# A change to a kernel

A Trainium2 kernel in raw Bass. Each change is traced through the code before it is run; then its result is given, and at the end why.

## The inputs

From the reference program:

~~~python
kernel_name = 'mk_prb_d2_jaxref_r8_f4cc2d'
~~~

The reference program's inputs, by name, type and shape:

~~~text
L0_attn_hidden_states: float32 [1, 1024, 512]
L0_attn_q_a_w: float32 [512, 192]
L0_attn_q_a_norm_w: float32 [192]
L0_attn_q_b_w: float32 [192, 6144]
L0_attn_kv_a_w: float32 [512, 128]
L0_attn_kv_a_norm_w: float32 [64]
L0_attn_kv_b_w: float32 [64, 8192]
L0_attn_o_w: float32 [4096, 512]
L0_attn_idx_wq_w: float32 [512, 2048]
L0_attn_idx_wk_w: float32 [512, 128]
L0_attn_idx_weights_w: float32 [512, 16]
L0_ffn_w1: float32 [1376, 512]
L0_ffn_w3: float32 [1376, 512]
L0_ffn_w2: float32 [512, 1376]
L0_ffn_lora_A1: float32 [16, 512]
L0_ffn_lora_B1: float32 [1376, 16]
L0_ffn_lora_A3: float32 [16, 512]
L0_ffn_lora_B3: float32 [1376, 16]
L0_ffn_lora_A2: float32 [16, 1376]
L0_ffn_lora_B2: float32 [512, 16]
L1_attn_Wq: float32 [512, 512]
L1_attn_Wkv: float32 [512, 256]
L1_attn_Wo: float32 [512, 512]
L1_attn_bo: float32 [512]
L1_ffn_inter_w: float32 [512, 2048]
L1_ffn_inter_b: float32 [2048]
L1_ffn_output_w: float32 [2048, 512]
L1_ffn_output_b: float32 [512]
~~~

## The kernel

This version passes the check below. Parts that the changes do not touch are left out, as marked.

~~~python
from contextlib import ExitStack
import numpy as np
import concourse.bass as bass
from concourse import mybir
F32 = mybir.dt.float32
F32R = mybir.dt.float32r
BF16 = mybir.dt.bfloat16
ALU = mybir.AluOpType
ACT = mybir.ActivationFunctionType
AX_X = mybir.AxisListType.X
P = 128
S = 1024
D = 512
ST = S // P
DT = D // P
# ... lines 16 to 19 left out
NOPE, ROPE, VD = 128, 64, 128
QKD = NOPE + ROPE
QR, KVR = 192, 64
QLOAD = ((0, 0, 0, P), (1, 0, P, QR), (1, QR - P, P, QR))
IH, ID, TOPK = 16, 128, 128
LAT = QR + KVR + ROPE + ID + IH
# ... lines 26 to 32 left out
START = 1
TAKEN = -3.0e38
MASK_OFF = [P * t * (t + 1) // 2 for t in range(ST + 1)]
def f32(ap):
    return ap.bitcast(F32)
# ... lines 38 to 80 left out
INDEX_AND_NETWORK += names("f0_", "zero b2_in b2_turned b2_high b2_low wf_done wh_done wl_done a2_high a2_low folded2 "
# ... lines 82 to 84 left out
ATTENTION0 += names("lq_", "raw_in tab_in wh_done wl_done q_mm q_evac add_done qh_done q_lo_done")
ATTENTION0 += names("oq_", "", raw_in_=4)
TO_QUERIES = names("oq_", "x_done stat var_done std_done rstd_done xn_done turned xh_done xl_done wh_done wl_done done "
# ... lines 88 to 110 left out
def mm3(pe, out, left, right, start, stop):
    (lh, ll), (rh, rl) = left, right
    pe.matmul(out, lh, rh, start=start, stop=False, skip_group_check=True)
    pe.matmul(out, lh, rl, start=False, stop=False, skip_group_check=True)
    return pe.matmul(out, ll, rh, start=False, stop=stop, skip_group_check=True)
# ... lines 116 to 118 left out
def opening(nc, ce, later, ix, ps, ident, ident_d, strip, strip_d, x, x_dram, q_b_w, kv_b_w, o_w, wabs_d, wvo_d, idx, xnh, xnl,
# ... lines 120 to 126 left out
    with ExitStack() as st:
# ... lines 128 to 133 left out
        w = cf.sb("op_w", [P, DT, LAT])
        wh = cf.sb("op_wh", [P, DT, LAT], F32R)
        wl = cf.sb("op_wl", [P, DT, LAT], F32R)
        qn = cf.sb("op_qn", [P, QR])
        kvn = cf.sb("op_kvn", [P, KVR])
        rope = cf.sb("op_rope", [P, ST, 2, ROPE // 2])
        rot = cf.sb("op_rot", [P, 4, ST, ROPE // 2])
        stats = cf.sb("op_stats", [P, ST, 6])
        mv = cf.sb("op_mv", [P, ST, 2])
        std = cf.sb("op_std", [P, ST])
        rstd = cf.sb("op_rstd", [P, ST])
        ss = cf.sb("op_ss", [P, 2, ST])
        rs = cf.sb("op_rs", [P, 2, ST])
        wabs = cf.sb("op_wabs", [P, NS, 2, 2, P])
        wvo = cf.sb("op_wvo", [P, NS, D])
        lat = x.rearrange("p t n -> p (t n)")[:, 0:ST * LAT].rearrange("p (t n) -> p t n", t=ST)
        sq = idx[:, 0:ST * 2 * P].rearrange("p (t n) -> p t n", t=ST)
        ql = sq
        kc = idx[:, ST * 2 * P:ST * 3 * P].rearrange("p (t n) -> p t n", t=ST)
        names = ("ident_in", "strip_in", "w_in", "c_in", "stat", "var_done", "std_done", "rstd_done", "xn_done", "x_turned",
                 "xh_done", "xl_done", "wh_done", "wl_done", "w_turned", "wT_done", "folded", "abs_done", "vo_done",
                 "pe_copied", "latted", "lat_done", "dve_step", "ss_done", "rms_done", "tok_done", "turned", "hi_done",
                 "lo_done", "vh_done")
        (ident_in, strip_in, w_in, c_in, stat, var_done, std_done, rstd_done, xn_done, x_turned, xh_done, xl_done, wh_done,
         wl_done, w_turned, wT_done, folded, abs_done, vo_done, pe_copied, latted, lat_done, dve_step, ss_done, rms_done,
         tok_done, turned, hi_done, lo_done, vh_done) = (ce.sem("op_" + n) for n in names)
        x_in = ce.sems("op_x_in", ST)
        raw_in, abs_out, vo_out = (ce.sems("op_" + n, NS) for n in ("raw_in", "abs_out", "vo_out"))
        wo_in = ce.sems("op_wo_in", NO)
        wq_v = q_b_w.rearrange("c (j m) -> j c m", m=2 * QKD)
        wkv_v = kv_b_w.rearrange("p (j a n) -> j a p n", a=2, n=NOPE + VD)
        wo_v = o_w.rearrange("(j a p) n -> j p a n", a=2, p=VD)
        bank_t, bank_tkv, bank_abs, bank_vo = 0, 1, 2, 3
        ce.begin()
        with nc.Block() as block:
            @block.sync
            def _(sp):
                def load(j):
                    s = j % NS
                    if j >= NS:
                        sp.wait_ge(w_turned, START + 2 * (j - NS) + 2)
                        sp.wait_ge(pe_copied, START + j - NS + 1)
                    for k, at, r0, r1 in QLOAD:
                        sp.dma_start(wq[at:at + r1 - r0, s, k], wq_v[j][r0:r1, :]).then_inc(raw_in[s], 16)
                    for a in range(2):
                        sp.dma_start(wkv[64 * a:64 * a + 64, s], wkv_v[j][a]).then_inc(raw_in[s], 16)
# ... lines 180 to 190 stand in the diff
                sp.dma_start(qn[:, :], qn_w.partition_broadcast(P)).then_inc(c_in, 16)
                sp.dma_start(kvn[:, :], kvn_w.partition_broadcast(P)).then_inc(c_in, 16)
                sp.dma_start(rope[:, :, :, :], rope_t.rearrange("(t p) e n -> p t e n", p=P)).then_inc(c_in, 16)
                load(2)
                for a in range(2):
                    for k in range(DT):
                        sp.dma_start(ix["w"][:, a, k], ix["w_v"][0][:, a, k]).then_inc(ix["raw_in"][a], 16)
                for j in range(3, NP):
                    load(j)
                sp.dma_start(strip[:, :], strip_d).then_inc(strip_in, 16)
                ix["landed"] = [(strip_in, 16)] + [(out[k], n * len(range(k, NP, NS)))
                                                   for out, n in ((abs_out, 16), (vo_out, 16)) for k in range(NS)]
            @block.tensor
            def _(pe):
                def turn_x(t):
                    pe.wait_ge(xn_done, START + t + 1)
                    if t >= 4:
                        pe.wait_ge(xl_done, START + t - 3)
                    for k in range(DT):
                        ins = pe.transpose(ps[:, 4 + t % 4, k * P:(k + 1) * P], x[:, t, k * P:(k + 1) * P], ident[:, :])
                    ins.then_inc(x_turned, 1)
                def turn_w(j):
                    s = j % NS
                    pe.wait_ge(raw_in[s], START + 80 * (j // NS + 1))
                    if j:
                        pe.wait_ge(wT_done, START + 2 * j)
                    for a in range(2):
                        for k in range(2):
                            at = a * PAIR + k * P
                            ins = pe.transpose(ps[:, bank_t, at:at + P], wq[:, s, k, a * QKD:a * QKD + NOPE], ident[:, :])
                    ins.then_inc(w_turned, 1)
                    pe.transpose(ps[:, bank_tkv, 0:P], wkv[:, s, 0:NOPE], ident[:, :])
                    pe.transpose(ps[:, bank_tkv, P:2 * P], wkv[:, s, NOPE:], ident[:, :]).then_inc(w_turned, 1)
                def fold(j):
                    s = j % NS
                    pe.wait_ge(wT_done, START + 2 * j + 2)
                    if j:
                        pe.wait_ge(abs_done, START + j)
                        pe.wait_ge(vo_done, START + j)
                    for a in range(2):
                        for k in range(2):
                            at = (2 * k + a) * 64
                            pe.matmul(ps[:, bank_abs, at:at + 64], wTq[:, s, a, k * P:k * P + P],
                                      wTkv[:, s, 0, a * 64:a * 64 + 64], start=True, stop=True)
                    pe.wait_ge(wo_in[j % NO], START + 16 * (j // NO + 1))
                    for a in range(2):
                        ins = pe.matmul(ps[64 * a:64 * a + 64, bank_vo, :], wTkv[:, s, 1, a * 64:a * 64 + 64],
# ... lines 238 to 250 stand in the diff
                def turn(t):
                    if t == 0:
                        pe.wait_ge(tok_done, START + 1)
                    if t >= 2:
                        pe.wait_ge(lo_done, START + t - 1)
                    b = 4 + t % 2
                    pe.transpose(ps[:, b, 0:P], kc[:, t], ident[:, :])
                    pe.transpose(ps[:, b, P:2 * P], lat[:, t, C_IK:C_IK + ID], ident[:, :])
                    for k in range(2):
# ... lines 260 to 268 stand in the diff
                    nonlocal piece
                    for _ in range(n):
                        index_queries(pe, ps, ix, xnh, xnl, 0, piece)
# ... lines 272 to 278 stand in the diff
                    if j == 4:
                        pe.wait_ge(ix["wl_done"], START + 1)
                        pe.wait_ge(lat_done, START + ST)
                        first_queries(PIECES[0])
                turn(0)
                turn(1)
                fold(NP - 1)
                for t in range(2, ST, 2):
                    turn(t)
                    turn(t + 1)
                    if t < ST - 2:
                        first_queries(PIECES[t // 2])
            @block.scalar
            def _(act):
                def root(g):
                    act.wait_ge(var_done, START + g + 1)
                    mine = std[:, g * GR:g * GR + GR]
                    act.activation(mine, mine, ACT.Sqrt).then_inc(std_done, 1)
                def bring_x(t):
                    act.wait_ge(x_turned, START + t + 1)
                    act.copy(xnh[:, :, t * P:(t + 1) * P], bank4(ps, 4 + t % 4)).then_inc(xh_done, 1)
                def bring_w(j):
                    s = j % NS
                    if j >= NS:
                        act.wait_ge(folded, START + j - NS + 1)
                    act.wait_ge(w_turned, START + 2 * j + 1)
                    act.copy(wTq[:, s].rearrange("p a n -> p (a n)"), ps[:, bank_t, 0:2 * PAIR]).then_inc(wT_done, 1)
                    act.wait_ge(w_turned, START + 2 * j + 2)
                    act.copy(wTkv[:, s].rearrange("p e n -> p (e n)"), ps[:, bank_tkv, 0:2 * P]).then_inc(wT_done, 1)
                def take(j):
                    s = j % NS
                    act.wait_ge(folded, START + j + 1)
                    if j >= NS:
                        act.wait_ge(abs_out[s], START + 16 * (j // NS))
                        act.wait_ge(vo_out[s], START + 16 * (j // NS))
                    act.copy(wabs[:, s, :, :, 0:64], ps[:, bank_abs, 0:PAIR].rearrange(
                        "p (k a n) -> p k a n", k=2, a=2)).then_inc(abs_done, 1)
                    act.copy(wvo[:, s], ps[:, bank_vo, :]).then_inc(vo_done, 1)
                def store(j):
                    s = j % NS
                    act.wait_ge(pe_copied, START + j + 1)
                    act.wait_ge(abs_done, START + j + 1)
                    act.dma_start(wabs_d[j], wabs[:, s].rearrange("p k a n -> p (k a n)")).then_inc(abs_out[s], 16)
                    act.wait_ge(vo_done, START + j + 1)
                    act.dma_start(wvo_d[j], wvo[:, s]).then_inc(vo_out[s], 16)
                def bring_lat(t):
                    act.wait_ge(latted, START + t + 1)
                    act.copy(lat[:, t], ps[:, 6 + t % 2, 0:LAT]).then_inc(lat_done, 1)
                def high(t):
                    at = slice(t * P, (t + 1) * P)
                    b = 4 + t % 2
                    act.wait_ge(turned, START + t + 1)
# ... lines 331 to 351 stand in the diff
                    if j in (2, 3):
                        act.wait_ge(ix["raw_in"][j - 2], START + 64)
                        act.copy(ix["wh"][:, j - 2], ix["w"][:, j - 2]).then_inc(ix["wh_done"], 1)
                high(0)
                high(1)
                take(NP - 1)
                store(NP - 1)
                for t in range(2, ST):
                    high(t)
                    if t == 3:
                        act.wait_ge(tok_done, START + 1)
                        act.copy(vst[:, :, :], kc[:, :, 0:KVR]).then_inc(vh_done, 1)
            @block.vector
            def _(dve):
                n = 0
                def step(ins):
                    nonlocal n
                    n += 1
                    ins.then_inc(dve_step, 1)
                    dve.wait_ge(dve_step, START + n)
                for g in range(2):
                    for t in range(g * GR, g * GR + GR):
                        dve.wait_ge(x_in[t], START + 16)
                        dve.bn_stats(stats[:, t], x[:, t]).then_inc(stat, 1)
                    dve.wait_ge(stat, START + (2 * g + 1) * GR)
                    for t in range(g * GR, g * GR + GR):
                        dve.bn_aggr(mv[:, t], stats[:, t]).then_inc(stat, 1)
                    dve.wait_ge(stat, START + (2 * g + 2) * GR)
                    dve.tensor_scalar_add(std[:, g * GR:g * GR + GR], mv[:, g * GR:g * GR + GR, 1], EPS).then_inc(var_done, 1)
                for g in range(2):
                    dve.wait_ge(std_done, START + g + 1)
                    dve.reciprocal(rstd[:, g * GR:g * GR + GR], std[:, g * GR:g * GR + GR]).then_inc(rstd_done, 1)
                    dve.wait_ge(rstd_done, START + g + 1)
                    for t in range(g * GR, g * GR + GR):
                        dve.tensor_scalar(x[:, t], x[:, t], mv[:, t, 0:1], rstd[:, t:t + 1], ALU.subtract,
                                          ALU.mult).then_inc(xn_done, 1)
                for t in range(ST):
                    dve.wait_ge(xh_done, START + t + 1)
                    at = slice(t * P, (t + 1) * P)
                    dve.tensor_tensor(xnl[:, :, at], bank4(ps, 4 + t % 4), f32(xnh[:, :, at]),
                                      ALU.subtract).then_inc(xl_done, 1)
                dve.wait_ge(lat_done, START + ST)
                dve.wait_ge(c_in, START + 48)
                step(dve.tensor_tensor(sq, lat[:, :, 0:QR + KVR], lat[:, :, 0:QR + KVR], ALU.mult))
# ... lines 396 to 399 left out
                pe_pair = lat[:, :, C_PE:C_PE + ROPE].rearrange("p t (n e) -> p t n e", e=2)
                for j, (e, sc) in enumerate(((0, 0), (1, 1), (1, 0), (0, 1))):
                    ins = dve.tensor_tensor(rot[:, j], pe_pair[:, :, :, e], rope[:, :, sc, :], ALU.mult)
                step(ins)
                dve.tensor_tensor(kc[:, :, 64:96], rot[:, 0], rot[:, 1], ALU.subtract)
                dve.tensor_tensor(kc[:, :, 96:128], rot[:, 2], rot[:, 3], ALU.add)
                iw = lat[:, :, C_IW:C_IW + IH]
                dve.tensor_scalar(sg[:, :, :], iw, 0.0, 2.0, ALU.is_ge, ALU.mult)
                step(dve.tensor_scalar(aw[:, :, :], iw, IH ** -0.5 * ID ** -0.5, None, ALU.mult))
                step(dve.tensor_scalar(sg[:, :, :], sg[:, :, :], -1.0, None, ALU.add))
                dve.tensor_tensor(aw[:, :, :], aw[:, :, :], sg[:, :, :], ALU.mult)
                dve.wait_ge(rms_done, START + 1)
                step(dve.reciprocal(rs[:, :, :], ss[:, :, :]))
                for t in range(ST):
                    dve.scalar_tensor_tensor(out=ql[:, t, 0:QR], in0=lat[:, t, 0:QR], scalar=rs[:, 0, t:t + 1],
                                             in1=qn[:, :], op0=ALU.mult, op1=ALU.mult)
                    dve.scalar_tensor_tensor(out=ql[:, t, QR:], in0=lat[:, t, P:QR], scalar=rs[:, 0, t:t + 1],
                                             in1=qn[:, P:], op0=ALU.mult, op1=ALU.mult)
                    ins = dve.scalar_tensor_tensor(out=kc[:, t, 0:KVR], in0=lat[:, t, C_KV:C_KV + KVR],
                                                   scalar=rs[:, 1, t:t + 1], in1=kvn[:, :], op0=ALU.mult, op1=ALU.mult)
                ins.then_inc(tok_done, 1)
                for t in range(ST):
                    at = slice(t * P, (t + 1) * P)
                    b = 4 + t % 2
                    dve.wait_ge(hi_done, START + t + 1)
                    dve.tensor_tensor(kl[:, at], ps[:, b, 0:P], f32(kh[:, at]), ALU.subtract)
                    dve.tensor_tensor(ikl[:, at], ps[:, b, P:2 * P], f32(ikh[:, at]), ALU.subtract)
                    dve.tensor_tensor(xq[:, 2, at], ps[:, b, 2 * P:3 * P], f32(xq[:, 0, at]), ALU.subtract)
                    low = xq[QR - P:, 1, at]
                    dve.tensor_tensor(low, ps[QR - P:, b, 3 * P:], f32(low), ALU.subtract).then_inc(lo_done, 1)
                dve.wait_ge(vh_done, START + 1)
            @block.gpsimd
            def _(pool):
                def copy_rotary(j):
                    s = j % NS
                    pool.wait_ge(raw_in[s], START + 80 * (j // NS + 1))
                    if j >= NS:
                        pool.wait_ge(abs_out[s], START + 16 * (j // NS))
                    for k in range(2):
                        pair = wq[:, s, k].rearrange("p (a m) -> p a m", a=2)[:, :, NOPE:].rearrange(
                            "p a (n e) -> p a e n", e=2)
                        pool.tensor_copy(wabs[:, s, k, :, 64:96], pair[:, :, 0, :])
                        ins = pool.tensor_copy(wabs[:, s, k, :, 96:128], pair[:, :, 1, :])
                    ins.then_inc(pe_copied, 1)
# ... lines 444 to 451 stand in the diff
                        pool.wait_ge(ix["wh_done"], START + j - 2)
                        pool.tensor_tensor(ix["wl"][:, j - 3], ix["w"][:, j - 3], f32(ix["wh"][:, j - 3]),
                                           ALU.subtract).then_inc(ix["wl_done"], 1)
def index_weights(cx, ce, wq_w):
    return dict(w=cx.sb("ix_w", [P, 2, DT, P]), wh=cx.sb("ix_wh", [P, 2, DT, P], F32R),
                wl=cx.sb("ix_wl", [P, 2, DT, P], F32R), raw_in=ce.sems("ix_raw_in", 2), wh_done=ce.sem("ix_wh_done"),
                wl_done=ce.sem("ix_wl_done"), projected=ce.sem("ix_projected"), w_v=wq_w.rearrange("(k p) (j a n) -> j p a k n", p=P, a=2, n=ID))
def index_queries(pe, ps, ix, xnh, xnl, a, piece):
    h, k = divmod(piece, DT)
    at = slice(max(h * HALF, P), (h + 1) * HALF)
    out = ps[:, 6:8, :].rearrange("p b n -> p (b n)")[:, at]
    ins = mm3(pe, out, (ix["wh"][:, a, k], ix["wl"][:, a, k]), (xnh[:, k, at], xnl[:, k, at]), k == 0, k == DT - 1)
    if piece == 2 * DT - 1:
        ins.then_inc(ix["projected"], 1)
F0_CHUNKS = -(-F0 // P)
R3 = 96
MID, LOW = slice(32, 64), slice(64, R3)
COPIES = [slice(32 * r, 32 * r + R0) for r in range(3)]
def f0_size(u):
    return min(P, F0 - P * (u // 2))
def query_memory(c0):
    return dict(wraw=c0.sb("lq_wraw", [P, 4, P]), wsplit=c0.sb("lq_wsplit", [P, 2, D], F32R))
def query_weights(qm):
    def four(t):
        return t.rearrange("p (c b n) -> p c b n", c=2, b=2)
    return qm["wraw"].rearrange("p (c b) n -> p c b n", c=2), four(qm["wsplit"][:, 0]), four(qm["wsplit"][:, 1])
def f0_ahead(ce, qm, x, w1, w3, A1, B1, A3, B3):
    fz = dict(br=qm["wraw"][:, :, 0:R3], a13s=qm["wsplit"][0:R3], bs=ce.sb("f0_bs", [R3, 2, P], F32R),
              bf=qm["wraw"][MID, :, R3:], a13=x[0:R3, 4:6], early=x[:, 6:8], w=(w1, w3), A=(A1, A3), B=(B1, B3))
    for n in ("cleared", "a13_high", "a13_low", "b_turned", "b_high", "b_low", "folded"):
        fz[n] = ce.sem("f0_" + n)
    fz["a13_in"], fz["b_in"], fz["w_in"] = (ce.sems("f0_" + n, k) for n, k in (("a13_in", 2), ("b_in", 4), ("w_in", 4)))
    return fz
def f0_load_w(sp, fz, dst, u):
    k, m = divmod(u, 2)
    n = f0_size(u)
    sp.dma_start(dst[0:n], fz["w"][m][k * P:k * P + n, :]).then_inc(fz["w_in"][u % 4], 16)
def f0_load_b(sp, fz, u):
    k, m = divmod(u, 2)
    n = f0_size(u)
    for r in COPIES:
        sp.dma_start(fz["br"][0:n, u % 4, r], fz["B"][m][k * P:k * P + n, :]).then_inc(fz["b_in"][u % 4], 16)
# ... lines 494 to 510 left out
def f0_low_b(pool, fz, u):
# ... lines 512 to 515 left out
    pool.tensor_tensor(mine, fz["bf"][:, 0:n // rest], f32(mine), ALU.subtract).then_inc(fz["b_low"], 1)
# ... lines 517 to 520 left out
def f0_low_a(pool, fz, m):
    pool.wait_ge(fz["a13_high"], START + m + 1)
    pool.tensor_tensor(fz["a13s"][LOW, m], fz["a13"][LOW, m], f32(fz["a13s"][LOW, m]), ALU.subtract).then_inc(
# ... lines 524 to 533 left out
        ins = pe.matmul(o, fz["a13s"][:, m, j * P:(j + 1) * P], fz["bs"][:, u % 2, 0:n], start=False, stop=True,
                        skip_group_check=True)
    ins.then_inc(fz["folded"], 1)
def index_scores(nc, ps, xnh, xnl, ix, ikh, ikl, aw, sg, idx, ident, q_b_w, kv_b_w, o_w, wabs_d, wvo_d,
                 fz):
    with ExitStack() as st:
        c = Ctx(nc, st)
        w, wh, wl, w_v = ix["w"], ix["wh"], ix["wl"], ix["w_v"]
        raw_in, wh_done, wl_done = ix["raw_in"], ix["wh_done"], ix["wl_done"]
# ... lines 543 to 579 left out
        with nc.Block() as block:
            @block.sync
            def _(sp):
# ... lines 583 to 596 left out
                with sp.Fori(0, NP - 1) as i:
                    for a in range(2):
                        sp.wait_ge(wl_done, START + i * 2 + 2)
# ... lines 600 to 621 left out
            def _(pool):
# ... lines 623 to 633 left out
                with pool.Fori(0, NP - 1) as i:
                    copy_rotary(i)
                    for a in range(2):
                        pool.wait_ge(wh_done, START + i * 2 + a + 3)
                        pool.tensor_tensor(wl[:, a], w[:, a], f32(wh[:, a]), ALU.subtract).then_inc(wl_done, 1)
# ... lines 639 to 645 left out
            def _(pe):
                def project(n, a, piece):
                    if piece == 0:
                        pe.wait_ge(wl_done, START + n + 1)
                    index_queries(pe, ps, ix, xnh, xnl, a, piece)
# ... lines 651 to 660 left out
                def fold(i):
                    pe.wait_ge(fT_done, START + i + 1)
                    for a in range(2):
                        for k in range(2):
                            at = 2 * P + (2 * k + a) * 64
                            pe.matmul(ps[:, 5, at:at + 64], fTq[:, a, k * P:k * P + P], fTkv[:, 0, a * 64:a * 64 + 64],
                                      start=True, stop=True)
                    pe.wait_ge(fo_in, START + i * 16 + 16)
                    for a in range(2):
                        ins = pe.matmul(ps[64 * a:64 * a + 64, 4, :], fTkv[:, 1, a * 64:a * 64 + 64], fo[:, a, :],
                                        start=True, stop=True)
                    ins.then_inc(folded, 1)
                def score(i, a, more):
# ... lines 674 to 677 left out
                    for t in range(FIRST, ST):
# ... lines 679 to 692 left out
                        if (a, t) == (1, 1):
                            fold(i)
# ... lines 695 to 706 left out
            def _(act):
                def split_w(j, a):
                    act.wait_ge(raw_in[a], START + j * 64 + 64)
                    act.copy(wh[:, a], w[:, a]).then_inc(wh_done, 1)
# ... lines 711 to 752 left out
            def _(dve):
                def split_iq(n, a):
                    dve.wait_ge(iqh_done, START + n + 1)
                    dve.tensor_tensor(iql[:, a, FIRST * P:], ps_iq[:, FIRST * P:], f32(iqh[:, a, FIRST * P:]),
                                      ALU.subtract).then_inc(iql_done, 1)
# ... lines 758 to 785 left out
def lora_ffn(nc, tag, ps, ident, xnh, xnl, x, x_dram, fz, w2, A2, B2, beside, qm, qsems, first_weights, table_d, tables, top_done):
# ... lines 787 to 790 left out
    with ExitStack() as st:
# ... lines 792 to 795 left out
        wh = c.sb(tag + "_wh", [P, 4, D], F32R)
        wl = c.sb(tag + "_wl", [P, 4, D], F32R)
# ... lines 798 to 803 left out
        names = ("zero", "b2_in", "b2_turned", "b2_high", "b2_low", "wf_done", "wh_done", "wl_done", "a2_high", "a2_low", "folded2", "w2f_done", "hidden",
                 "h_done", "g_done", "gh_done", "gl_done", "w2h_done", "w2l_done", "used", "summed", "x_in",
                 "x_done")
        (zero, b2_in, b2_turned, b2_high, b2_low, wf_done, wh_done,
         wl_done, a2_high, a2_low, folded2, w2f_done, hidden, h_done, g_done, gh_done, gl_done, w2h_done,
# ... lines 809 to 816 left out
        def late(k):
            if k == 0:
                return (wh[:, 2:4].rearrange("p a n -> p (a n)"), wl[:, 2:4].rearrange("p a n -> p (a n)"), wh[:, 0],
                        wl[:, 0])
            r, at = (k - 1) % 3, slice(k % 2 * D, (k % 2 + 1) * D)
            return xnh[:, r], xnl[:, r], xnh[:, 3, at], xnl[:, 3, at]
        c.begin()
        with nc.Block() as block:
            @block.sync
            def _(sp):
# ... lines 827 to 857 left out
                sp.wait_ge(wl_done, START + NU)
# ... lines 859 to 870 left out
            def _(pe):
                def turn(u):
                    f0_turn(pe, ps, ident, fz, u)
                def fold(u):
                    pe.wait_ge(wf_done, START + u - 1)
                    pe.wait_ge(wh_done, START + u - 1)
                    f0_fold(pe, ps, ident, fz, wr[:, u % 4], u)
# ... lines 878 to 892 left out
                def up(u):
                    k, m = divmod(u, 2)
                    n = size[k]
                    pe.wait_ge(wl_done, START + u + 1)
                    for half in range(2):
# ... lines 898 to 900 left out
                        for j in range(DT):
                            at = slice(j * P, j * P + n)
                            ins = mm3(pe, ps[0:n, 2 * m + half, :], (wh[:, u % 4, at], wl[:, u % 4, at]),
                                      (xnh[:, j, tok], xnl[:, j, tok]), j == 0, j == DT - 1)
# ... lines 905 to 907 left out
                def down(k):
# ... lines 909 to 915 left out
                    for t in range(ST):
                        at = slice(t * P, (t + 1) * P)
                        ins = mm3(pe, ps[:, t, :], (gh[0:n, at], gl[0:n, at]), (w2h[0:n, :], w2l[0:n, :]), k == 0,
# ... lines 919 to 925 left out
                for u in range(NU):
                    if u + AHEAD < NU:
                        fold(u + AHEAD)
# ... lines 929 to 942 left out
            def _(act):
# ... lines 944 to 951 left out
                def bring(u):
                    n = size[u // 2]
                    act.wait_ge(folded, START + u + 1)
                    if u >= 4:
                        act.wait_ge(wl_done, START + u - 3)
                        act.wait_ge(hidden, START + 2 * (u - 3))
                    act.copy(split(wh[:, u % 4])[:, :, 0:n], bank(4 + u % 2)[:, :, 0:n]).then_inc(wh_done, 1)
# ... lines 959 to 975 left out
                def highs(k):
                    n = size[k]
                    gh, gl, w2h, w2l = late(k)
                    if k == 0:
                        act.wait_ge(wl_done, START + NU)
# ... lines 981 to 1012 left out
                for k in range(1, NC):
                    highs(k)
                    if k == 4:
                        act.wait_ge(qsems["raw_in"], START + 16)
                        act.copy(q_wh, wraw).then_inc(qsems["wh_done"], 1)
# ... lines 1018 to 1020 left out
            def _(pool):
                def low(u):
                    n = size[u // 2]
                    pool.wait_ge(wf_done, START + u + 1)
                    pool.wait_ge(wh_done, START + u + 1)
                    pool.tensor_tensor(split(wl[:, u % 4])[:, :, 0:n], split(wf[:, u % 4])[:, :, 0:n],
                                       split(f32(wh[:, u % 4]))[:, :, 0:n], ALU.subtract).then_inc(wl_done, 1)
                def low_b(u):
                    f0_low_b(pool, fz, u)
                def low_a2(k):
                    n = size[k]
                    pool.wait_ge(a2_high, START + k + 1)
                    pool.tensor_tensor(a2s[LOW, k % 2, 0:n], a2r[LOW, k % 2, 0:n], f32(a2s[LOW, k % 2, 0:n]),
                                       ALU.subtract).then_inc(a2_low, 1)
# ... lines 1035 to 1041 left out
                def lows(k):
# ... lines 1043 to 1045 left out
                    pool.tensor_tensor(gl[0:n, :], g[0:n, k], f32(gh[0:n, :]), ALU.subtract).then_inc(gl_done, 1)
                    pool.wait_ge(w2h_done, START + k + 1)
                    pool.tensor_tensor(w2l[0:n, :], w2f[0:n, k], f32(w2h[0:n, :]), ALU.subtract).then_inc(w2l_done, 1)
# ... lines 1049 to 1053 left out
                pool.wait_ge(wl_done, START + 1)
                low(1)
                pool.wait_ge(wl_done, START + 2)
                low_b(3)
                low_a2(0)
                for u in range(NU):
                    if u + AHEAD < NU:
                        low(u + AHEAD)
                        pool.wait_ge(wl_done, START + u + AHEAD + 1)
# ... lines 1063 to 1066 left out
                    if u == 0:
                        pool.wait_ge(b2_high, START + 2)
                        pool.tensor_tensor(b2s[MID], b2f[MID], f32(b2s[MID]), ALU.subtract).then_inc(b2_low, 1)
# ... lines 1070 to 1075 left out
                for k in range(1, NC):
                    lows(k)
                    if k == 4:
                        pool.wait_ge(qsems["wh_done"], START + 1)
                        pool.tensor_tensor(q_wl, wraw, f32(q_wh), ALU.subtract).then_inc(qsems["wl_done"], 1)
# ... lines 1081 to 1295 left out
def latent_queries(nc, ps, ident, xq, wabs_d, qm, qsems, tables):
# ... lines 1297 to 1307 left out
    def make(c, sems):
        wraw, wh, wl = query_weights(qm)
# ... lines 1310 to 1313 left out
        raw_in, tab_in, wh_done, wl_done = (qsems[n] for n in ("raw_in", "tab_in", "wh_done", "wl_done"))
# ... lines 1315 to 1323 left out
        def pe_piece(pe, pair, k):
            _, a, g = pieces[k]
            n = pair * NPC + k
            pe.wait_ge(wl_done, START + pair + 1)
# ... lines 1328 to 1330 left out
            parts = ((wh[:, 0, a], xq[:, 0, at]), (wh[:, 0, a], xq[:, 2, at]), (wl[:, 0, a], xq[:, 0, at]),
                     (wh[:, 1, a], xq[:, 1, at]), (wl[:, 1, a], xq[:, 1, at]))
# ... lines 1333 to 1357 left out
        def pool_low(pool, pair, k):
# ... lines 1359 to 1361 left out
            pool.tensor_tensor(ql[:, a, at], t1[:, g], f32(qh[:, a, at]), ALU.subtract).then_inc(q_lo_done, 1)
        def act_weights(act, pair):
            act.wait_ge(raw_in, START + pair * 16 + 16)
            act.wait_ge(q_mm, START + pair * NPC)
            act.copy(wh, wraw).then_inc(wh_done, 1)
        def pool_weights(pool, pair):
            pool.wait_ge(wh_done, START + pair + 1)
            pool.tensor_tensor(wl, wraw, f32(wh), ALU.subtract).then_inc(wl_done, 1)
# ... lines 1370 to 1423 left out
        def sp_hook(sp, i, left):
            if left > 1:
                sp.wait_ge(wl_done, START + i + 2)
# ... lines 1427 to 1429 left out
        q.update(tables_free=tables_free, ready=ready, pe=pe_hook, dve=dve_hook, act=act_hook, pool=pool_hook, sp=sp_hook, pe_first=pe_first,
                 dve_first=dve_first, act_first=act_first, pool_first=pool_first, sp_first=sp_first)
# ... lines 1432 to 1447 left out
def load_group(sp, qkd, qst, kst, q_in, k_in, g, at=slice(0, S)):
# ... lines 1449 to 1464 left out
def outputs_to_queries(nc, c, ps, ident, x, ctx_d, wvo_d, raw_in, xnh, xnl, wq, wkv, qkd, v32, ctxn, raw, sums, qst, kst, q_in,
# ... lines 1466 to 1471 left out
    NW = D + 2 * KD
# ... lines 1473 to 1492 left out
    with ExitStack() as st:
# ... lines 1494 to 1496 left out
        wh = [t[:, k] for t in (ahead["h"], ahead["l"], wh_more) for k in range(2)]
        wl = cf.sb("oq_wl", [P, DT, NW], F32R)
# ... lines 1499 to 1510 left out
        names = ("x_done", "stat", "var_done", "std_done", "rstd_done", "xn_done", "turned", "xh_done", "xl_done",
                 "wh_done", "wl_done", "done", "hi_done", "lo_done", "ones_done", "formed")
        (x_done, stat, var_done, std_done, rstd_done, xn_done, turned, xh_done, xl_done, wh_done, wl_done, done,
# ... lines 1514 to 1521 left out
        with nc.Block() as block:
            @block.sync
            def _(sp):
                def load_block(n):
                    m = BLOCKS[n]
                    if n >= 2:
                        sp.wait_ge(wl_done, START + n - 1)
# ... lines 1529 to 1560 left out
            def _(pool):
                def low_block(n):
                    pool.wait_ge(wh_done, START + n + 1)
                    at = slice(BLOCKS[n] * P, (BLOCKS[n] + 1) * P)
                    pool.tensor_tensor(wl[:, :, at], w[:, n % 2], f32(wh[BLOCKS[n]]), ALU.subtract).then_inc(wl_done, 1)
                for half, k, s, u in steps:
                    pool.wait_ge(split_done[s], START + u + 1)
                    pool.tensor_tensor(ol_w[:, s], wr[:, s], f32(oh_w[:, s]), ALU.subtract).then_inc(wvl_done[s], 1)
# ... lines 1569 to 1579 left out
            def _(act):
# ... lines 1581 to 1584 left out
                def high_x(t):
                    act.wait_ge(turned, START + t + 1)
                    act.copy(xnh[:, :, t * P:(t + 1) * P], bank4(ps, t)).then_inc(xh_done, 1)
                def high_block(n):
                    act.wait_ge(w_in[n % 2], START + LANDED[n])
                    act.copy(wh[BLOCKS[n]], w[:, n % 2]).then_inc(wh_done, 1)
# ... lines 1591 to 1625 left out
            def _(dve):
# ... lines 1627 to 1643 left out
                def normal(t):
                    if t >= 4:
                        dve.wait_ge(turned, START + t - 3)
                    dve.tensor_scalar(norm[t % 4], x[:, t], mv[:, t, 0:1], rstd[:, t:t + 1], ALU.subtract,
                                      ALU.mult).then_inc(xn_done, 1)
                def low_x(t):
                    dve.wait_ge(xh_done, START + t + 1)
                    at = slice(t * P, (t + 1) * P)
                    dve.tensor_tensor(xnl[:, :, at], bank4(ps, t), f32(xnh[:, :, at]), ALU.subtract).then_inc(xl_done, 1)
# ... lines 1653 to 1661 left out
                def low(n):
# ... lines 1663 to 1665 left out
                    dve.tensor_tensor(ol[:, m, at], ps[:, n % 4, :], f32(oh[:, m, at]), ALU.subtract).then_inc(lo_done, 1)
                for half, k, s, u in steps:
                    dve.wait_ge(split_done[s], START + u + 1)
                    dve.tensor_tensor(cl[:, s], cr[:, s], f32(ch[:, s]), ALU.subtract).then_inc(cl_done[s], 1)
# ... lines 1670 to 1707 left out
            def _(pe):
# ... lines 1709 to 1726 left out
                def task(n):
                    kind, m, h = tasks[n]
                    if n == 0:
                        pe.wait_ge(wl_done, START + len(BLOCKS))
                        pe.wait_ge(xl_done, START + 4)
                    if h == 1 and tasks[n - 1][2] == 0:
                        pe.wait_ge(xl_done, START + ST)
# ... lines 1734 to 1738 left out
                    for k in range(DT):
                        if kind == "T":
                            a1, a2 = slice(m * P, (m + 1) * P), slice(h * HALF, (h + 1) * HALF)
                            ins = mm3(pe, ps[:, n % 4, :], (wh[m][:, k], wl[:, k, a1]), (xnh[:, k, a2], xnl[:, k, a2]),
# ... lines 1743 to 1749 left out
                for half, k, s, u in steps:
                    pe.wait_ge(cl_done[s], START + u + 1)
                    pe.wait_ge(wvl_done[s], START + u + 1)
                    for t in range(4):
                        at = slice(t * P, (t + 1) * P)
                        ins = mm3(pe, ps[:, 4 * half + t, :], (ch[:, s, at], cl[:, s, at]), (oh_w[:, s], ol_w[:, s]),
# ... lines 1756 to 1809 left out
def low_first(pool, ahead, k):
    pool.wait_ge(ahead["high"], START + k + 1)
    pool.tensor_tensor(ahead["l"][:, k], ahead["r"][:, k], f32(ahead["h"][:, k]), ALU.subtract).then_inc(ahead["low"], 1)
def grouped_attention(nc, ps, ident, strip, qkd, raw_d, inv_d, v32, ctxn, qst, kst, q_in, k_in, rest, nmax, nT,
                      first, ahead, xnh, xnl, w1, b1_d, over):
# ... lines 1815 to 1833 left out
    with ExitStack() as st:
# ... lines 1835 to 1845 left out
        with nc.Block() as block:
            @block.sync
            def _(sp):
                def load(g):
                    for p in range(2):
                        sp.wait_ge(st_done[p], START + (g - NB + 1) * NSTEP)
                    load_group(sp, qkd, qst, kst, q_in, k_in, g)
                def store(g, half):
                    sp.wait_ge(ctx_done, START + g * 2 + half + 1)
                    sp.dma_start(raw_d[g][half], raw[:, half]).then_inc(raw_out[half], 16)
                def spread(g, half):
                    store(g, half)
                    sp.wait_ge(raw_out[half], START + 16 * (g + 1))
                    spread_sums(sp, g, half, raw_d, ctxn, rest)
                for g in range(G1):
# ... lines 1861 to 1871 left out
                    if g + NB < G1:
                        load(g + NB)
# ... lines 1874 to 1881 left out
                store(G1 - 1, 1)
            @block.tensor
            def _(pe):
# ... lines 1885 to 1937 left out
                for g in range(G1):
                    done = lead
                    for s in range(NSTEP):
# ... lines 1941 to 1957 left out
                        if g == G1 - 1:
# ... lines 1959 to 1963 left out
                            ins = mm3(pe, ps[:, 4 + 2 * k + half, :], (ahead["h"][:, k, i], ahead["l"][:, k, i]),
                                      (xnh[:, i, at], xnl[:, i, at]), i == 0, i == DT - 1)
# ... lines 1966 to 2042 left out
def heads_and_ffn(nc, ps, xnh, xnl, x, ctxn, raw_d, inv_d, rest, wo, bo, w1, w2, b2_d, out_d, ahead):
# ... lines 2044 to 2046 left out
    with ExitStack() as st:
# ... lines 2048 to 2068 left out
        def parts(i):
            if i == 0:
                return gh[:, :], gl[:, :]
            return xnh[:, (i - 1) % DT], xnl[:, (i - 1) % DT]
# ... lines 2073 to 2075 left out
        with nc.Block() as block:
# ... lines 2077 to 2104 left out
            def _(pe):
                def up(k):
                    pe.wait_ge(w1l_done, START + k + 1)
                    for half in range(1 if k == 1 else 0, 2):
# ... lines 2109 to 2111 left out
                        for j in range(DT):
                            ins = mm3(pe, ps[:, bank(k, half), :], (w1h[k % RW][:, j], w1l[k % RW][:, j]),
                                      (xnh[:, j, tok], xnl[:, j, tok]), j == 0, j == DT - 1)
                        ins.then_inc(hidden, 1)
                def down(i):
# ... lines 2117 to 2119 left out
                    for t in ((4, 5, 6, 7, 0, 1, 2, 3) if i == 0 else range(ST)):
# ... lines 2121 to 2123 left out
                        ins = mm3(pe, ps[:, t, :], (hi[:, at], lo[:, at]), (w2h[:, i % RW], w2l[:, i % RW]), i == 0,
# ... lines 2125 to 2176 left out
            def _(pool):
                def low1(k):
                    pool.wait_ge(w1h_done, START + k + 1)
                    pool.tensor_tensor(w1l[k % RW], w1r[raw_slot(k)], f32(w1h[k % RW]), ALU.subtract).then_inc(
                        w1l_done, 1)
                def low2(i):
                    pool.wait_ge(w2h_done, START + i + 1)
                    pool.tensor_tensor(w2l[:, i % RW], w2r[:, i % RW], f32(w2h[:, i % RW]), ALU.subtract).then_inc(
# ... lines 2185 to 2190 left out
            def _(dve):
# ... lines 2192 to 2198 left out
                for i in range(NK):
                    hi, lo = parts(i)
                    dve.wait_ge(gh_done, START + i + 1)
                    dve.tensor_tensor(lo, whole(i), f32(hi), ALU.subtract).then_inc(gl_done, 1)
# ... lines 2203 to 2241 left out
def two_layers(nc, ins, consts, out):
    ident_d, strip_d, rope_d, cos_d, sin_d = consts
# ... lines 2244 to 2250 left out
    I = lambda n: ins[n]
    with ExitStack() as top:
        c = Ctx(nc, top)
        ps = top.enter_context(nc.psum_tensor("ps", [P, 8, HALF], F32))
        ident = c.sb("ident", [P, P])
# ... lines 2256 to 2264 left out
        with ExitStack() as layer0:
# ... lines 2266 to 2273 left out
            qsems = {n: c0.sem("lq_" + n) for n in ("raw_in", "tab_in", "wh_done", "wl_done")}
            with ExitStack() as early:
                ce = Ctx(nc, early)
                xnh = ce.sb("xnh0", [P, DT, S], F32R)
                xnl = ce.sb("xnl0", [P, DT, S], F32R)
# ... lines 2279 to 2283 left out
                with ExitStack() as index:
# ... lines 2285 to 2290 left out
                    opening(nc, ce, (first_sems, attention_sems), ix, ps, ident, ident_d, strip, strip_d, x, x0_d, I("L0_attn_q_b_w"), I("L0_attn_kv_b_w"),
                            I("L0_attn_o_w"), wabs_d, wvo_d, idx, xnh, xnl, I("L0_attn_q_a_w"), I("L0_attn_kv_a_w"),
                            I("L0_attn_idx_wk_w"), I("L0_attn_idx_weights_w"), I("L0_attn_q_a_norm_w"),
                            I("L0_attn_kv_a_norm_w"), rope_d, xq, kh, kl, vst, ikh, ikl, aw, sg)
                    index_scores(nc, ps, xnh, xnl, ix, ikh, ikl, aw, sg, idx, ident, I("L0_attn_q_b_w"), I("L0_attn_kv_b_w"),
                                 I("L0_attn_o_w"), wabs_d, wvo_d, fz)
                lora_ffn(nc, "f0", ps, ident, xnh, xnl, x, x0_d, fz, I("L0_ffn_w2"), I("L0_ffn_lora_A2"), I("L0_ffn_lora_B2"),
# ... lines 2298 to 2309 left out
        with ExitStack() as layer1:
            c1 = Ctx(nc, layer1)
            xnh = c1.sb("xnh1", [P, DT, S], F32R)
            xnl = c1.sb("xnl1", [P, DT, S], F32R)
# ... lines 2314 to 2326 left out
            with ExitStack() as inner:
# ... lines 2328 to 2336 left out
                outputs_to_queries(nc, ca, ps, ident, x, ctx0_d, wvo_d, outs_in, xnh, xnl, I("L1_attn_Wq"), I("L1_attn_Wkv"), qkd,
                                   v32, ctxn, rest["raw"], rest["sums"], qst, kst, q_in, k_in, strip, nmax, nT, first,
                                   ahead, [Ctx.named[f"a0_ctx_out{h}"] for h in range(2)])
                grouped_attention(nc, ps, ident, strip, qkd, raw_d, inv_d, v32, ctxn, qst, kst, q_in, k_in, rest, nmax,
                                  nT, first, ahead, xnh, xnl, I("L1_ffn_inter_w"), I("L1_ffn_inter_b"),
                                  (attention_sems, layer1_sems[0]))
            heads_and_ffn(nc, ps, xnh, xnl, x, ctxn, raw_d, inv_d, rest, I("L1_attn_Wo"), I("L1_attn_bo"),
# ... lines 2344 to 2355 left out
    ident = np.eye(P, dtype=np.float32)
# ... lines 2357 to 2365 left out
def kernel(**inputs):
# ... lines 2367 to 2374 left out
    for name, a in constants().items():
        a = np.ascontiguousarray(a)
        arrays[name] = a
        consts.append(nc.dram_tensor(name, a.shape, F32, kind="ExternalInput").ap())
# ... lines 2379 to 2382 left out
~~~

## The check

Each version is built for the chip and then run in the instruction-level simulator with its race detector on. The run must end, and the outputs must be finite and agree with the reference within bounds. A version can fail by a data race, a semaphore race, a deadlock, NaN or inf, wrong values, a read of memory that it has not written, or a refusal by the build. The simulator fills memory that was never written with NaN and refuses most reads of bytes that still belong to an earlier tile.

## Change 1, to the kernel above

~~~diff
--- before.py
+++ after.py
@@ -180,11 +180,10 @@
                     if j >= NO:
                         sp.wait_ge(folded, START + j - NO + 1)
                     sp.dma_start(wo[:, j % NO], wo_v[j]).then_inc(wo_in[j % NO], 16)
+                sp.dma_start(ident[:, :], ident_d).then_inc(ident_in, 16)
+                load(0)
                 for t in range(ST):
                     sp.dma_start(x[:, t], x_dram[t * P:(t + 1) * P, :]).then_inc(x_in[t], 16)
-                    if t == 3:
-                        sp.dma_start(ident[:, :], ident_d).then_inc(ident_in, 16)
-                load(0)
                 for src, c0, n in ((q_a_w, 0, QR), (kv_a_w, C_KV, KVR + ROPE), (wk_w, C_IK, ID), (ww_w, C_IW, IH)):
                     sp.dma_start(w[:, :, c0:c0 + n], src.rearrange("(k p) n -> p k n", p=P)).then_inc(w_in, 16)
                 load(1)
@@ -238,13 +237,13 @@
                                         wo[:, j % NO, a, :], start=True, stop=True)
                     ins.then_inc(folded, 1)
                 def project(t):
-                    if t == 0:
-                        pe.wait_ge(xl_done, START + ST)
-                        pe.wait_ge(wl_done, START + 1)
+                    pe.wait_ge(xl_done, START + t + 1)
                     if t >= 2:
                         pe.wait_ge(lat_done, START + t - 1)
                     at = slice(t * P, (t + 1) * P)
                     for k in range(DT):
+                        if t == 0 and k % 2 == 0:
+                            pe.wait_ge(wl_done, START + k // 2 + 1)
                         ins = mm3(pe, ps[:, 6 + t % 2, 0:LAT], (xnh[:, k, at], xnl[:, k, at]), (wh[:, k], wl[:, k]),
                                   k == 0, k == DT - 1)
                     ins.then_inc(latted, 1)
@@ -260,9 +259,9 @@
                         ins = pe.transpose(ps[:, b, (2 + k) * P:(3 + k) * P], ql[:, t, k * P:(k + 1) * P], ident[:, :])
                     ins.then_inc(turned, 1)
                 pe.wait_ge(ident_in, START + 16)
+                turn_w(0)
+                fold(0)
                 for t in range(ST):
-                    if t == 4:
-                        turn_w(0)
                     turn_x(t)
                 piece = 0
                 def first_queries(n):
@@ -272,7 +271,8 @@
                         piece += 1
                 for j in range(NP - 1):
                     turn_w(j + 1)
-                    fold(j)
+                    if j:
+                        fold(j)
                     if j < NM:
                         for t in range(4 * j, 4 * j + 4):
                             project(t)
@@ -331,21 +331,26 @@
                     act.copy(kh[:, at], ps[:, b, 0:P])
                     act.copy(ikh[:, at], ps[:, b, P:2 * P])
                     act.copy(xq[:, 0:2, at], ps[:, b, 2 * P:].rearrange("p (k n) -> p k n", k=2)).then_inc(hi_done, 1)
+                bring_w(0)
+                take(0)
+                store(0)
                 root(0)
                 root(1)
                 for t in range(ST):
                     if t == 4:
-                        bring_w(0)
                         act.wait_ge(w_in, START + 64)
-                        act.copy(wh[:, :, :], w[:, :, :]).then_inc(wh_done, 1)
+                        for k in range(0, DT, 2):
+                            act.copy(wh[:, k:k + 2], w[:, k:k + 2]).then_inc(wh_done, 1)
                     bring_x(t)
                 for j in range(NP - 1):
                     bring_w(j + 1)
-                    take(j)
+                    if j:
+                        take(j)
                     if j < NM:
                         for t in range(4 * j, 4 * j + 4):
                             bring_lat(t)
-                    store(j)
+                    if j:
+                        store(j)
                     if j == 3:
                         act.wait_ge(ss_done, START + 1)
                         act.activation(ss[:, :, :], ss[:, :, :], ACT.Sqrt).then_inc(rms_done, 1)
@@ -444,8 +449,9 @@
                 for c in later:
                     announce(pool, c)
                 copy_rotary(0)
-                pool.wait_ge(wh_done, START + 1)
-                pool.tensor_tensor(wl[:, :, :], w[:, :, :], f32(wh[:, :, :]), ALU.subtract).then_inc(wl_done, 1)
+                for k in range(0, DT, 2):
+                    pool.wait_ge(wh_done, START + k // 2 + 1)
+                    pool.tensor_tensor(wl[:, k:k + 2], w[:, k:k + 2], f32(wh[:, k:k + 2]), ALU.subtract).then_inc(wl_done, 1)
                 for j in range(1, NP):
                     copy_rotary(j)
                     if j in (3, 4):
~~~

### Trace

1. The hunks in order.
 - SP: the `ident` DMA and `load(0)` move ahead of the eight `x` loads (`ident_in`, `raw_in[0]`, `wo_in[0]`).
 - PE `project`: the wait `xl_done, START + ST` at t == 0 becomes `xl_done, START + t + 1` at each t. The single `wl_done` wait becomes two, at k = 0 and k = 2. Banks 6 and 7 are written.
 - PE body: `turn_w(0)` and `fold(0)` run before every `turn_x` (banks 0, 1, 2, 3).
 - PE pair loop: `fold(j)` is skipped for j = 0.
 - ACT: `bring_w(0)`, `take(0)`, `store(0)` run first. The `wh` copy splits in two, each with `wh_done` +1. `take` and `store` are skipped for j = 0 in the loop.
 - Pool: `wl` is produced in two halves, each with `wl_done` +1.

2. SP order. Does `load(0)` wait for anything? With j = 0, both `if j >= NS` and `if j >= NO` are false. It issues three QLOAD pieces and two `wkv` pieces, 5 * 16 = 80 on `raw_in[0]`, which matches `START + 80 * (j // NS + 1)`. The wait values on `x_in[t]`, `ident_in` and `w_in` do not change. The reorder is harmless to correctness.

3. Could the early pair 0 deadlock?
 - PE: `ident_in`, then `turn_w(0)` on `raw_in[0]` at 80; j = 0 skips the `wT_done` wait.
 - ACT: `bring_w(0)` needs `w_turned` at START+1 and START+2, both given by `turn_w(0)`.
 - PE: `fold(0)` needs `wT_done` START+2, which `bring_w(0)` gives, and `wo_in[0]` START+16 from SP.
 - ACT: `take(0)` needs `folded` START+1. `store(0)` needs `pe_copied` START+1, from `copy_rotary(0)`, which precedes the Pool's first `wh_done` wait and itself needs only `raw_in[0]`.
 - ACT then reaches `root(0)`; DVE's `var_done` depends on `x_in` alone.
 
 The chain ends, so no cycle arises here.

4. Later trips of the pair loop. At j = 0, PE runs `turn_w(1)` (`wT_done` START+2, already met) and `project(0..3)`. `project(2)` needs `lat_done` START+1: ACT reaches `bring_lat(0)` after `bring_w(1)`, whose `w_turned` START+4 came from `turn_w(1)`. At j = 1, `turn_w(2)` wants `wT_done` START+4, given by `bring_w(1)`; `fold(1)` wants `abs_done` and `vo_done` START+1, given by the early `take(0)`. At j = 6 the loop does `fold(6)`, and `fold(NP - 1)` follows, if NP is 8 (its definition is left out). Each pair is folded once and taken once, so the counts of `folded`, `abs_done` and `vo_done` keep their meaning.

5. The split weights. ACT copies `wh[:, 0:2]`, then `wh[:, 2:4]`; `wh_done` reaches START+1 and START+2. Pool waits `START + k // 2 + 1`, that is 1 and 2, and writes the matching half of `wl`. In `project(0)`, k = 0 waits START+1 and k = 2 waits START+2, before `wh[:, k]` and `wl[:, k]` of that half are read. Later t follow on the same queue. The operands remain SBUF tiles, legal for ACT and Pool. Values agree.

6. Reading `xnh` and `xnl` under the per-tile wait. `project(t)` waits `xl_done` START+t+1. DVE raises that count after waiting `xh_done` START+t+1, so both halves of columns `t * P` to `(t + 1) * P` are written before use. The SBUF operands are covered for every t.

7. The PSUM side of the removed wait. Question: what else did `xl_done, START + ST` hold back? `turn_x(t)` writes `ps[:, 4 + t % 4, ...]`: tiles 2 and 6 in bank 6, tiles 3 and 7 in bank 7. The readers are ACT, `act.copy(xnh[...], bank4(ps, 4 + t % 4))`, and DVE, `dve.tensor_tensor(xnl[:, :, at], bank4(ps, 4 + t % 4), ...)`. `project(t)` writes `ps[:, 6 + t % 2, 0:LAT]`, with LAT = 192 + 64 + 64 + 128 + 16 = 464 columns: `project(0)` in bank 6, `project(1)` in bank 7. The old wait for all eight tiles was what kept these apart.

8. What holds `project(0)` now, wait by wait:
 - On the PE queue, `turn_x(7)` waited `xl_done` START+4, so tiles 0 to 3 are read. That frees tile 2's use of bank 6, not tile 6's.
 - `turn_w(1)` waits `raw_in` (a DMA) and `wT_done` START+2. The latter came from `bring_w(0)`, now at the head of ACT's stream, so it no longer says anything about `bring_x`.
 - `xl_done` START+1 is weaker than the START+4 already met.
 - `wl_done` START+1 follows `wh_done` START+1, which ACT raises at `if t == 4`, before `bring_x(4)`. `wl_done` START+2 follows the second copy, also before `bring_x(4)`.
 
 None reaches `bring_x(6)` or DVE's seventh subtraction. After the `wh` copies ACT still has tiles 4 to 7 to bring, while PE may already have finished `turn_x(6)`, `turn_x(7)` and `turn_w(1)`.

9. Consequence. The first matmul of `project(0)` has `start=True` and overwrites columns 0 to 463 of bank 6 on all partitions, while ACT's copy and DVE's subtraction of tile 6 may be pending or running. PE program order covers only its own transpose write, not the other engines' reads. The Trainium skill's PSUM page states that a TensorE write beside a ScalarE or VectorE read in one bank and quadrant is a collision that the hardware does not arbitrate. `project(1)` repeats this in bank 7: its `xl_done` START+2 leaves tile 7 unread. By `project(2)`, `lat_done` START+1 comes from `bring_lat(0)`, after every `bring_x` on ACT, yet DVE's last subtraction is still covered only to `xl_done` START+4 or so.

10. Remaining place: `lat` lies over `x`. `bring_lat(0)` overwrites `x` columns only after `latted`, behind every `turn_x` on PE, and DVE's normalisation precedes those transposes. That aliasing is ordered.

11. Weighing. No deadlock or build fault appears, and the semaphore counts are sound. The certain defect is the missing order between reads of tiles 6 and 7 in banks 6 and 7 and the writes of `project(0)` and `project(1)`. Wrong values need an unlucky schedule, but the absent order holds on any, so a detector of unordered accesses should report it first. The forecast is a data race on PSUM bank 6.

Verdict before the run: it fails with a data race (chance of passing: 5 in 100).

### Result

The version failed with a data race.

~~~text
PsumBankConflict: PSUM bank conflict (core 0): PE WRITE(ps) and the earlier Activation READ(ps) both use PSUM bank 6, partitions 0-31, and nothing orders them: the earlier instruction is Activation instruction #17 and engine PE is only synchronized with Activation instructions through #13.
Prior Instruction I-635 : ACT TensorCopy wait:S[op_x_turned]>=8 out=[dt.float32r@xnh0_set+768:[[4096, 128], [1024, 4], [1, 128]]] in=[dt.float32@ps_set+3072:[[4096, 128], [1, 512]]]  update:S[op_xh_done]++1
Current Instruction I-308 :  PE Matmult wait:S[op_wl_done]>=2 out=[dt.float32@ps_set+3072:[[4096, 128], [1, 464]]] in=[dt.float32r@op_wh_set:[[1856, 128], [1, 464]], dt.float32r@xnh0_set:[[4096, 128], [1, 128]]] start_tensor_calc=True stop_tensor_calc=False tile_size=(128, 128) tile_position=(0, 0) 
~~~

## Trying a fix

Steps 7 to 9 found this fault. Activation's wait `op_x_turned`>=8 is START + 7, so its read is `bring_x(6)`; PE's `op_wl_done`>=2 is START + 1, at k = 0 of `project(0)`. PE's order with Activation ends at #13, short of #17.

~~~diff
--- before.py
+++ after.py
@@ -238,5 +238,5 @@
                     ins.then_inc(folded, 1)
                 def project(t):
-                    pe.wait_ge(xl_done, START + t + 1)
+                    pe.wait_ge(xl_done, START + min(t + ST - 1, ST))
                     if t >= 2:
                         pe.wait_ge(lat_done, START + t - 1)
~~~

`project(0)` now waits for seven subtractions and `project(1)` for eight. Each subtraction follows its `xh_done`, so both readers of tile 6 leave bank 6, and both of tile 7 leave bank 7, before the overwrite. The operands stay covered. No deadlock arises, since ACT and DVE need only PE's earlier transposes and `w_in`. The remaining risk is a second fault in the moved pair 0 or in left-out lines, but the printed counts agree. Chance of passing: 91 in 100.

The patched version passed the check.

The run confirms that the raised count closes the race and that the check finds no second fault; the patched version was not run on a chip. The patch cures the fault. It gives up most of the per-tile overlap: `project(0)` waits for seven of eight subtractions, later calls for all. The forecast's "need only PE's earlier transposes and `w_in`" is false: ACT also waits `folded`, `pe_copied` and `var_done`, and DVE waits `x_in`.

## Why change 1 failed

Before PE overwrites a PSUM bank in quadrants that another engine reads, some wait, or a barrier that drains, must reach the last reader there on every such engine. Where nothing else does so, raising the wait that counts tiles is one cure, as here. In the kernel before the change, the one wait for all eight tiles gave that order. The Trainium skill's PSUM page says that a TensorE write overlapping a ScalarE read of one bank and quadrant raises an error and the read mostly returns wrong data, so on a chip the values can be wrong where they overlap (not run).

The trace in hindsight. The forecast was right, and by the real cause. Steps 7 and 8 decided it, and both hold. Step 3 passes over `announce(pool, c)`, whose body is left out, before `copy_rotary(0)`; step 4 leans on NP, also left out. The further pairs in step 9, DVE's subtraction of tile 6 beside `project(0)`, `project(1)` in bank 7 and DVE's read before `project(2)`, are not named by the message and rest on the printed waits alone; the patched version orders them all, since `project(0)` waits START+7 and `project(1)` and `project(2)` wait START+8. Its pass also supports step 3's pair-0 chain and step 5's split weights, both unchanged in it, though no run tested either alone.

To carry over. When a wait for all tiles is narrowed to one tile, list every PSUM bank the old wait also protected, and check that the new count, or another wait, covers the last reader of the bank about to be written, not just the SBUF operands about to be read.
